# Gated cross-attention block followed by a routed mixture-of-experts feed-forward

A Trainium2 kernel in raw Bass, and a series of changes to it. Each change is traced through the code, then its result is given.

The kernel runs one instruction stream per engine and orders them with counted semaphores only. A software-pipelined loop over the batch rows computes scores, softmax and values: the tensor engine fills the PSUM banks `psA`, `psB`, `psO` and `psY`, and the scalar and vector engines empty them. `invert(b)` divides the value sums by the denominators into `oT`, `output(b)` projects `oT` into `psY`, and `add_residual(b)` adds the result to `xr`. `logits`, `choose`, `ranks` and `place` give each token an expert and a row number, and Pool scatters the rows to DRAM. A second phase fetches the rows tile by tile, applies the two expert matrices with `up`, `gate` and `down`, and stores each row at its token's place.

## The inputs

The reference program's inputs, by name, type and shape:

~~~text
x: float32 [16, 256, 128]
ctx_1024: float32 [16, 64, 128]
mask_1x1xSxS2_ik0: int32 [1, 1, 256, 64]
g_xattn: float32 [1]
g_ffn: float32 [1]
L0_xattn_wq: float32 [128, 128]
L0_xattn_bq: float32 [128]
L0_xattn_wk: float32 [128, 128]
L0_xattn_bk: float32 [128]
L0_xattn_wv: float32 [128, 128]
L0_xattn_bv: float32 [128]
L0_xattn_wo: float32 [128, 128]
L0_xattn_bo: float32 [128]
L0_ffn_router_w: float32 [128, 8]
L0_ffn_router_b: float32 [8]
L0_ffn_w1: float32 [8, 128, 1024]
L0_ffn_b1: float32 [8, 1024]
L0_ffn_w2: float32 [8, 512, 128]
L0_ffn_b2: float32 [8, 128]
~~~

## The kernel

This version passes the check below. Parts that the changes do not touch are left out, as marked.

~~~python
from contextlib import ExitStack
import concourse.bass as bass
from concourse import mybir
ALU = mybir.AluOpType
ACT = mybir.ActivationFunctionType
AX = mybir.AxisListType
F32 = mybir.dt.float32
F32R = mybir.dt.float32r
BF16 = mybir.dt.bfloat16
I32 = mybir.dt.int32
P = 128
MASKED = -(2.0 ** 100)
def need(eng, sem, value):
    if isinstance(value, int) and value <= 0:
        return
    eng.wait_ge(sem, value)
def gated_xattn_moe(nc, x, ctx_in, mask, g_xattn, g_ffn, wq, bq, wk, bk, wv, bv, wo, bo,
                    router_w, router_b, w1, b1, w2, b2, out):
    B, S, D = x.shape
    C = ctx_in.shape[1]
    H = 16
    DK = D // H
    E = router_w.shape[1]
    F2 = w1.shape[2]
    F = F2 // 2
    FB = F // P
    TB = S // P
    T = B * TB
    N = B * S
    G = 4
    HG = H // G
    SLOT = P // G
    H2 = H // 2
    PAIRS = H // 2
    SCALE = float(DK) ** -0.5
    EPS = 1e-5
    CH = 4
    CT = T // CH
    NF = 4
    FP = NF // 2
    SG = 4
    KB = B // 2
    ROW = 2 * D + 8
    REGION = N + P
    FT = T + E - 1
    SPARE = FT - T
    ROWS = E * REGION + SPARE * P
    NO_TOKEN = 2 * N
    GT = 4 * TB
    GROUPS = [(0, 3), (3, 6), (6, 9), (9, 11), (11, 13), (13, 16)]
    LAST_GROUP = len(GROUPS) - 1
    EARLY = 3
    ET = GROUPS[EARLY][1] * TB
# ... lines 54 to 59 left out
    LATE = B - 4
# ... lines 61 to 64 left out
    routed = nc.dram_tensor("routed_rows", (ROWS, ROW), F32, kind="Internal").ap()
    pad_block = routed[E * REGION:E * REGION + P, :].rearrange("(a b) r -> a (b r)", a=16)
    out_rows = out.rearrange("b s d -> (b s) d")
    with ExitStack() as stack:
        def sb(name, shape, dt=F32):
            return stack.enter_context(nc.sbuf_tensor("sb_" + name, shape, dt))
        def sem(name):
            return stack.enter_context(nc.semaphore(name))
# ... lines 73 to 156 left out
        NR = T1
# ... lines 158 to 182 left out
        def bank(name, n=1):
            return stack.enter_context(nc.psum_tensor("ps_" + name, [P, n * 512], F32))
# ... lines 185 to 199 left out
        k_psum, k_evac, k4_ready, k8_act, k8_dve = (
            sem(n) for n in ("k_psum", "k_evac", "k4_ready", "k8_act", "k8_dve"))
        one_ready, qm_pool = sem("one_ready"), sem("qm_pool")
        v_psum, v_ready, v_zero, wv_swapped = sem("v_psum"), sem("v_ready"), sem("v_zero"), sem("wv_swapped")
        tanh_done, bv_ready, bo_psum, bo_sum, bo_ready, b1_turned, b1_ready, b2_ready = (
            sem(n) for n in ("tanh_done", "bv_ready", "bo_psum", "bo_sum", "bo_ready", "b1_turned", "b1_ready", "b2_ready"))
        stats_done, rstd_ready, xh_dve, xh_act = (sem(n) for n in ("stats_done", "rstd_ready", "xh_dve", "xh_act"))
        rstd_step, rstd2_step = sem("rstd_step"), sem("rstd2_step")
        t_psum, t_evac, q_psum, q_ready, qm_ready = (
            sem(n) for n in ("t_psum", "t_evac", "q_psum", "q_ready", "qm_ready"))
        a_psum, a_max, shift_hi, shift_ready, shift_psum, sm_ready = (
            sem(n) for n in ("a_psum", "a_max", "shift_hi", "shift_ready", "shift_psum", "sm_ready"))
        b_psum, p_ready, pv_done, inv_ready, o_ready = (
            sem(n) for n in ("b_psum", "p_ready", "pv_done", "inv_ready", "o_ready"))
        wo_psum, xb_ready, x2_ready, st2_done, mv2_ready, rstd2_ready, h_ready = (
            sem(n) for n in ("wo_psum", "xb_ready", "x2_ready", "st2_done", "mv2_ready", "rstd2_ready", "h_ready"))
        sigmoid_set = sem("sigmoid_set")
        t2_psum, t2_evac, lg_psum, lg_ready = (sem(n) for n in ("t2_psum", "t2_evac", "lg_psum", "lg_ready"))
        route_dve, onehot_ready, rank_psum, rank_read, region_ready, pos_ready, scattered = (
            sem(n) for n in ("route_dve", "onehot_ready", "rank_psum", "rank_read", "region_ready", "pos_ready", "scattered"))
        table_dve, table1_ready, table_ready, pad_ready, padded = (
            sem(n) for n in ("table_dve", "table1_ready", "table_ready", "pad_ready", "padded"))
        scattered1, w1_act = sem("scattered1"), sem("w1_act")
        row_in = [sem(f"row_in{k}") for k in range(NR)]
        stored = [sem(f"stored{k}") for k in range(NR)]
# ... lines 225 to 228 left out
        W_IN = 8 * 16
        W_PARTS = 4
        W_BIG = (2 * W_PARTS + 1) * 16
        IDENT = 2
        CONSTANTS = 14
        FIRST = -1
        def streamed(b):
            return NF <= b < B
        def turned_by(b):
            return FP + b - NF + 1
        def in_pair(b):
            return b // 2 + 1 if b < NF else turned_by(b)
        def up_bank(k):
            return (psA[:, 0:512], psB[3][:, :])[k]
        def gate_bank(k):
            return (psA[:, 512:1024], psB[2][:, :])[k]
        def turn2_bank(b):
            return psB[1] if b < B - 2 else psB[0]
        def rank_bank(n):
            return psB[2] if n < LAST_GROUP else psB[0]
        def has(b):
            return 0 <= b < B
        block = stack.enter_context(nc.Block())
# ... lines 252 to 280 left out
            def fetch(u, k):
                need(sp, stored[k], 16 * u)
                r = sp.value_load(tile_row[0:1, bass.ds(NR * u + k, 1)], min_val=0, max_val=ROWS - P)
                sp.dma_start(fr[:, k, :], routed[bass.ds(r, P), :]).then_inc(row_in[k], 16)
# ... lines 285 to 300 left out
        def _(pool):
# ... lines 302 to 323 left out
            def rstd(c):
                t0, t1 = c * SG, (c + 1) * SG
                pool.wait_ge(stats_done, 2 * t1)
                need(pool, rstd_ready, 2 * c)
                pool.tensor_scalar(neg1[:, 0:SG], mv1[:, t0:t1, 0], -1.0, None, ALU.mult).then_inc(rstd_step, 1)
                pool.tensor_scalar(ve1[:, 0:SG], mv1[:, t0:t1, 1], EPS, None, ALU.add).then_inc(rstd_step, 1)
                pool.wait_ge(rstd_step, 2 * c + 2)
                pool.tensor_tensor(rstd1[:, t0:t1], ve1[:, 0:SG], minus_half[:, 0:SG], ALU.pow).then_inc(rstd_ready, 1)
                pool.wait_ge(rstd_ready, 2 * c + 1)
                pool.tensor_tensor(nmr1[:, t0:t1], neg1[:, 0:SG], rstd1[:, t0:t1], ALU.mult).then_inc(rstd_ready, 1)
            def add_bias(b):
                pool.wait_ge(bo_ready, 1)
                pool.wait_ge(t_psum, in_pair(b))
                pool.tensor_tensor(xr[:, b * TB:(b + 1) * TB, 0:D], xr[:, b * TB:(b + 1) * TB, 0:D],
                                   bo_g[:, None, :].to_broadcast([P, TB, D]), ALU.add).then_inc(xb_ready, 1)
            def queries(b):
                pool.wait_ge(q_ready, in_pair(b))
                pool.tensor_copy(qm[:, b, :], qT[:, b, :]).then_inc(qm_pool, 1)
            def scatter(t):
# ... lines 343 to 345 left out
                pool.indirect_dma_start(
                    routed[:, :], bass.IndirectOffsetOnAxis(ap=pos[:, t:t + 1], axis=0),
                    xr[:, t, :], None, bounds_check=ROWS - 1, oob_is_err=True)\
                    .then_inc(scattered1 if t < ET else scattered, 16)
            def rstd_2(b):
                par = b % 2
                pool.wait_ge(mv2_ready, TB * (b + 1))
                need(pool, h_ready, TB * (b - 1))
                need(pool, rstd2_ready, 2 * b)
                pool.tensor_scalar(neg2[:, :], mv2[:, par, :, 0], -1.0, None, ALU.mult).then_inc(rstd2_step, 1)
                pool.tensor_scalar(ve2[:, :], mv2[:, par, :, 1], EPS, None, ALU.add).then_inc(rstd2_step, 1)
                pool.wait_ge(rstd2_step, 2 * b + 2)
                pool.tensor_tensor(rstd2[:, par, :], ve2[:, :], minus_half[:, 0:TB], ALU.pow).then_inc(rstd2_ready, 1)
                pool.wait_ge(rstd2_ready, 2 * b + 1)
                pool.tensor_tensor(nmr2[:, par, :], neg2[:, :], rstd2[:, par, :], ALU.mult).then_inc(rstd2_ready, 1)
            for c in range(4):
                rstd(c)
# ... lines 363 to 365 left out
            for i in range(0, B):
                room = 3 if i in (B - 4, B - 3) else 2
                if i < B - 1 and sent < ready:
                    pool.wait_ge(b_psum, G * (i + 1))
                    scatter(sent)
                    sent += 1
# ... lines 372 to 377 left out
                if i == B - 1:
                    pool.wait_ge(p_ready, G * (B - 1) + 1)
                while sent < ready and room:
                    scatter(sent)
# ... lines 382 to 399 left out
            def residual(t):
                e = pool.value_load(tile_expert[0:1, t:t + 1], min_val=0, max_val=E - 1)
                k = t % NR
                pool.wait_ge(row_in[k], 16 * (t // NR + 1))
                pool.tensor_tensor(fr[:, k, 0:D], fr[:, k, 0:D],
                                   b2_g[:, bass.ds(e, 1), :].rearrange("p o d -> p (o d)"), ALU.add).then_inc(res_ready, 1)
            def store(t):
                u, k = t // NR, t % NR
                pool.wait_ge(fo_ready[k], u + 1)
                pool.indirect_dma_start(
                    out_rows, bass.IndirectOffsetOnAxis(ap=fr[:, k, 2 * D:2 * D + 1].bitcast(I32), axis=0),
                    fo[:, k, :], None, bounds_check=N - 1, oob_is_err=False).then_inc(stored[k], 16)
# ... lines 412 to 441 left out
        def _(act):
            act.dma_start(mask_i[:, :, :], mask.rearrange("a b (t p) c -> p (a b t) c", p=P)).then_inc(mask_sem, 16)
            act.dma_start(b_k[:, :], bk.rearrange("(d o) -> d o", o=1)).then_inc(wk_sem, 16)
            act.dma_start(w_q[:, :], wq).then_inc(wqk_sem, 16)
            act.dma_start(b_q[:, :], bq.rearrange("(d o) -> d o", o=1)).then_inc(wqk_sem, 16)
            def values_in(c):
# ... lines 448 to 455 left out
            def normalize(j):
                act.wait_ge(rstd_ready, 2 * (j + 1))
                for k in range(1, 4, 2):
                    t = 4 * j + k
                    act.activation(xh[:, j % 2, k, :], xr[:, t, 0:D], ACT.Identity, bias=nmr1[:, t:t + 1],
                                   scale=rstd1[:, t:t + 1]).then_inc(xh_act, 1)
# ... lines 462 to 468 left out
            def turn_out(j):
                act.wait_ge(t_psum, j + 1)
                act.activation(turned[:, j % 2, :], (psO, psY)[j % 2][:, :], ACT.Copy).then_inc(t_evac, 1)
            def rows_out(b):
                act.wait_ge(t_psum, turned_by(b))
                act.wait_ge(q_psum, turned_by(b) - 2)
                act.activation(turned[:, b % 2, 0:S], psB[1][:, S:2 * S], ACT.Copy).then_inc(t_evac, 1)
            def queries(j):
                act.wait_ge(q_psum, j + 1)
                act.activation(qT[:, 2 * j:2 * j + 2, :].rearrange("p b s -> p (b s)"),
                               (psA, psO)[j % 2][:, 0:512], ACT.Identity, bias=b_q[:, 0:1]).then_inc(q_ready, 1)
            def queries_out(b):
                act.wait_ge(q_psum, turned_by(b))
                act.activation(qT[:, b, :], psB[0][:, S:2 * S], ACT.Identity, bias=b_q[:, 0:1]).then_inc(q_ready, 1)
            def keys(c):
                act.wait_ge(k_psum, c + 1)
                act.activation(kT[:, KB * c:KB * c + KB, :].rearrange("p b c -> p (b c)"), psA[:, c * 512:(c + 1) * 512],
                               ACT.Identity, bias=b_k[:, 0:1]).then_inc(k_evac, 1)
            def keys8(c, h):
                act.wait_ge(k_evac, c + 1)
                act.wait_ge(const_dve, 4)
                act.activation(k8[:, KB * c:KB * c + KB, h, :], kT[:, KB * c:KB * c + KB, :], ACT.Copy,
                               scale=head8[:, h:h + 1]).then_inc(k8_act, 1)
            act.wait_ge(ctx_psum, 2)
            act.activation(ctxT[:, 8:16, :, :],
                           psY[:, :].rearrange("p (b c) -> p b c", b=8)[:, :, None, :].to_broadcast([P, 8, 2, C]), ACT.Copy).then_inc(ctx_evac1, 1)
            act.wait_ge(wk_sem, 32)
            keys(0)
# ... lines 497 to 515 left out
            def exps(i):
                need(act, pv_done, i)
                if i == 0:
                    act.wait_ge(k4_ready, 2 * HG)
                    act.wait_ge(k8_dve, H2)
                for g in range(G):
                    act.wait_ge(b_psum, G * i + g + 1)
                    act.activation(pT[:, g, :, :].rearrange("p a s -> p (a s)"), psB[g][:, :], ACT.Exp, scale=SCALE)\
                        .then_inc(p_ready, 1)
            def norm2(b):
                par = b % 2
# ... lines 527 to 531 left out
            def logits_out(b):
                act.wait_ge(lg_psum, b + 1)
                if streamed(logits_at[b] + 3):
                    act.wait_ge(q_psum, turned_by(logits_at[b] + 3))
                act.activation(lg_raw[:, TB * b:TB * (b + 1), :].rearrange("p t e -> p (t e)"), psB[0][:, 0:TB * E], ACT.Copy)\
                    .then_inc(lg_ready, 1)
            def turn2_out(b):
                act.wait_ge(t2_psum, b + 1)
                need(act, lg_psum, b - 1)
                if streamed(b + 6):
                    act.wait_ge(t_psum, turned_by(b + 6))
                act.activation(h2T[:, b % 2, :], turn2_bank(b)[:, 0:S], ACT.Copy).then_inc(t2_evac, 1)
            def shifts(b):
                act.wait_ge(shift_psum, b + 1)
                need(act, b_psum, G * (b - 1))
                act.activation(sm[:, b % 2, :], psY16[:, 0:S], ACT.Copy).then_inc(sm_ready, 1)
# ... lines 548 to 566 left out
            def weights(t):
                k = t % 2
                e = act.value_load(tile_expert[0:1, t:t + 1], min_val=0, max_val=E - 1)
                need(act, a_psum2, t - 1)
                act.activation(w_1s[:, k, 0:F], w_1[:, bass.ds(e, 1), 0:F].rearrange("p o f -> p (o f)"), ACT.Copy)\
                    .then_inc(w1_act, 1)
            def rows(t):
                k = t % 2
                act.wait_ge(fx_psum, t + 1)
                need(act, a_psum2, t - 1)
                act.activation(fxT[:, k, :], psB[1][:, 0:P], ACT.Copy).then_inc(fx_ready, 1)
# ... lines 578 to 618 left out
        def _(dve):
# ... lines 620 to 637 left out
            dve.wait_ge(const_dve, 5)
            dve.tensor_tensor(of_head[:, :], of_slot[:, 0:HG], of_slot[:, HG:2 * HG], ALU.add).then_inc(const_dve, 1)
            dve.memset(shift[:, :, :], 0.0).then_inc(shift_zero, 1)
            dve.wait_ge(const_dve, 7)
            dve.tensor_copy(shift_cols[:, :, :].rearrange("p k (a c) -> p (k a) c", c=C),
                            of_head[:, :, None].to_broadcast([P, HG, C])).then_inc(const_dve, 1)
            dve.wait_ge(const_pool, CONSTANTS)
            dve.tensor_copy(rev_expert[:, :], rev_int[:, :]).then_inc(const_dve, 1)
# ... lines 646 to 648 left out
            dve.tensor_copy(ctxT[:, 0:8, :, :],
                            psO[:, :].rearrange("p (b c) -> p b c", b=8)[:, :, None, :].to_broadcast([P, 8, 2, C])).then_inc(ctx_evac, 1)
            dve.wait_ge(mask_sem, 16)
            dve.tensor_scalar(mask_b[:, :, :, :], mask_i[:, :, None, :].to_broadcast([P, TB, 2, C]), 0.0, MASKED,
                              ALU.is_equal, ALU.mult).then_inc(mask_dve, 1)
            def statistics(c):
                t0, t1 = c * SG, (c + 1) * SG
                dve.wait_ge(x_in[t0 // CT], 16)
                need(dve, stats_done, 2 * t0)
                for t in range(t0, t1):
                    dve.bn_stats(stats[:, t - t0, :], xr[:, t, 0:D]).then_inc(stats_done, 1)
                dve.wait_ge(stats_done, t0 + t1)
                for t in range(t0, t1):
                    dve.bn_aggr(mv1[:, t, :], stats[:, t - t0, :]).then_inc(stats_done, 1)
            def queries(j):
                dve.wait_ge(q_ready, j + 1)
                dve.tensor_copy(qm[:, 2 * j:2 * j + 2, :], qT[:, 2 * j:2 * j + 2, :]).then_inc(qm_ready, 1)
            def normalize(j):
                dve.wait_ge(rstd_ready, 2 * j + 1)
                for k in range(0, 4, 2):
                    t = 4 * j + k
                    dve.tensor_scalar(xh[:, j % 2, k, :], xr[:, t, 0:D], mv1[:, t, 0:1], rstd1[:, t:t + 1],
                                      ALU.subtract, ALU.mult).then_inc(xh_dve, 1)
            def keys4(c, h):
                dve.wait_ge(k_evac, c + 1)
                dve.tensor_scalar(k4[:, KB * c:KB * c + KB, h, :], kT[:, KB * c:KB * c + KB, :], head4[:, h:h + 1], None,
                                  ALU.mult).then_inc(k4_ready, 1)
            def keys8(c, h):
                dve.wait_ge(k_evac, c + 1)
                dve.tensor_scalar(k8[:, KB * c:KB * c + KB, h, :], kT[:, KB * c:KB * c + KB, :], head8[:, h:h + 1], None,
                                  ALU.mult).then_inc(k8_dve, 1)
            statistics(0)
            dve.wait_ge(wv_sem, 16)
# ... lines 682 to 699 left out
            keys4(1, 0)
            def biases():
                dve.wait_ge(w_in, W_IN)
                dve.tensor_copy(b_vb[:, :], b_v[:, 0:1].to_broadcast([P, P])).then_inc(bv_ready, 1)
            def output_bias():
                dve.wait_ge(bo_psum, 1)
                dve.tensor_tensor(bo_g[:, :], psO[:, P:2 * P], b_o[:, :], ALU.add).then_inc(bo_sum, 1)
                dve.tensor_copy(b1T[:, :, :].rearrange("p e k -> p (e k)"), psO[:, 0:E * F2 // P])\
                    .then_inc(b1_ready, 1)
                dve.wait_ge(bo_sum, 1)
                dve.wait_ge(tanh_done, 1)
                dve.tensor_scalar(bo_g[:, :], bo_g[:, :], tanh_g[:, 0:1], None, ALU.mult).then_inc(bo_ready, 1)
            dve.wait_ge(const_dve, 12)
            def invert(b):
                dve.wait_ge(pv_done, b + 1)
                need(dve, o_ready, b)
                dve.reciprocal(inv[:, :], psO[:, S:2 * S]).then_inc(inv_ready, 1)
                dve.wait_ge(inv_ready, b + 1)
                need(dve, wo_psum, b)
                dve.tensor_tensor(oT[:, :], psO[:, 0:S], inv[:, :], ALU.mult).then_inc(o_ready, 1)
            def maximum(b, t):
                dve.wait_ge(a_psum, TB * b + t + 1)
                dve.tensor_reduce(top[:, b % 2, t, :], psA[:, :].rearrange("p (h k) -> p h k", k=C), AX.X,
                                  ALU.max).then_inc(a_max, 1)
            def add_residual(b):
                dve.wait_ge(wo_psum, b + 1)
                dve.wait_ge(xb_ready, b + 1)
                dve.scalar_tensor_tensor(out=xr[:, TB * b:TB * (b + 1), 0:D],
                                         in0=psY[:, 0:S].rearrange("p (t d) -> p t d", d=D),
                                         scalar=tanh_g[:, 0:1], in1=xr[:, TB * b:TB * (b + 1), 0:D],
                                         op0=ALU.mult, op1=ALU.add).then_inc(x2_ready, 1)
            def statistics2(b):
                dve.wait_ge(x2_ready, b + 1)
                for k in range(TB):
                    dve.bn_stats(st2[:, k, :], xr[:, TB * b + k, 0:D]).then_inc(st2_done, 1)
            def moments2(b):
                dve.wait_ge(st2_done, TB * (b + 1))
                need(dve, rstd2_ready, 2 * (b - 1))
                for k in range(TB):
                    dve.bn_aggr(mv2[:, b % 2, k, :], st2[:, k, :]).then_inc(mv2_ready, 1)
            def shift_high(b):
                dve.wait_ge(a_max, TB * (b + 1))
                need(dve, shift_psum, b)
                if b == 0:
                    dve.wait_ge(shift_zero, 1)
                dve.tensor_scalar(shift_parts[:, :, :, 0:HG], tops[:, b % 2, :, :, :], -1.0, None, ALU.mult)\
                    .then_inc(shift_hi, 1)
            def shift_low(b):
                dve.wait_ge(shift_hi, b + 1)
                dve.scalar_tensor_tensor(out=shift_parts[:, :, :, HG:2 * HG], in0=tops[:, b % 2, :, :, :], scalar=-1.0,
                                         in1=shift_parts[:, :, :, 0:HG], op0=ALU.mult, op1=ALU.subtract)\
                    .then_inc(shift_ready, 1)
            def choose(n):
                b0, b_end = GROUPS[n]
                t0, t1 = b0 * TB, b_end * TB
                nt = t1 - t0
                r = 7 * n
                dve.wait_ge(lg_ready, b_end)
                dve.tensor_tensor(lg[:, 0:nt, :], lg_raw[:, t0:t1, :], b_r[:, None, :].to_broadcast([P, nt, E]), ALU.add)\
                    .then_inc(route_dve, 1)
                dve.wait_ge(route_dve, r + 1)
                dve.tensor_reduce(lmax[:, 0:nt], lg[:, 0:nt, :], AX.X, ALU.max).then_inc(route_dve, 1)
                dve.wait_ge(route_dve, r + 2)
                dve.tensor_tensor(leq[:, 0:nt, :], lg[:, 0:nt, :], lmax[:, 0:nt, None].to_broadcast([P, nt, E]),
                                  ALU.is_equal).then_inc(route_dve, 1)
                dve.wait_ge(route_dve, r + 3)
                dve.tensor_tensor(lrev[:, 0:nt, :], leq[:, 0:nt, :], rev_expert[:, None, :].to_broadcast([P, nt, E]),
                                  ALU.mult).then_inc(route_dve, 1)
                dve.wait_ge(route_dve, r + 4)
                dve.tensor_reduce(lbest[:, 0:nt], lrev[:, 0:nt, :], AX.X, ALU.max).then_inc(route_dve, 1)
                dve.wait_ge(route_dve, r + 5)
                dve.tensor_tensor(onehot[:, t0:t1, :], lrev[:, 0:nt, :], lbest[:, 0:nt, None].to_broadcast([P, nt, E]),
                                  ALU.is_equal).then_inc(onehot_ready, 1)
            def place(n):
                b0, b_end = GROUPS[n]
                t0, t1 = b0 * TB, b_end * TB
                nt = t1 - t0
                r = 7 * n
                dve.wait_ge(rank_psum, n + 1)
                need(dve, region_ready, n)
                dve.tensor_tensor(slot[:, 0:nt, :], rank_bank(n)[:, 0:nt * E].rearrange("p (t e) -> p t e", e=E),
                                  region0[:, None, :].to_broadcast([P, nt, E]), ALU.add).then_inc(route_dve, 1)
                dve.wait_ge(route_dve, r + 6)
                dve.tensor_tensor(region0[:, :], rank_bank(n)[:, nt * E:(nt + 1) * E], region0[:, :], ALU.add)\
                    .then_inc(region_ready, 1)
                dve.tensor_tensor(slot1[:, 0:nt, :], slot[:, 0:nt, :], onehot[:, t0:t1, :], ALU.mult).then_inc(route_dve, 1)
                dve.wait_ge(route_dve, r + 7)
                with nc.allow_low_precision(reason="row numbers: integers below 2**24"):
                    dve.tensor_reduce(pos[:, t0:t1], slot1[:, 0:nt, :], AX.X, ALU.add).then_inc(pos_ready, 1)
            for i in range(FIRST, B - 1):
# ... lines 790 to 793 left out
                if i == FIRST:
                    queries(1)
                    biases()
                if i == 0:
                    output_bias()
                    statistics(3)
                if has(i - 1):
                    add_residual(i - 1)
                    statistics2(i - 1)
                    moments2(i - 1)
                for n, (b0, b_end) in enumerate(GROUPS):
                    if place_at[n] == i:
                        place(n)
                if has(i + 1):
                    maximum(i + 1, 1)
                if has(i + 1):
                    shift_high(i + 1)
                    shift_low(i + 1)
                if i == FIRST:
                    for h in range(1, HG):
                        keys4(1, h)
                    for h in range(HG, H2):
                        keys8(1, h)
                if 0 <= i < 4:
                    statistics(4 + i)
                for n, (b0, b_end) in enumerate(GROUPS):
                    if choose_at[n] == i:
                        choose(n)
            chain = [0]
            def link(ins):
                chain[0] += 1
                ins.then_inc(table_dve, 1)
                dve.wait_ge(table_dve, chain[0])
            def first_table():
                link(dve.tensor_tensor(count_i, region0[0:1, :], region_first[0:1, :], ALU.subtract))
                link(dve.tensor_scalar(count_i, count_i, -P, None, ALU.bitwise_and))
                link(dve.tensor_copy(full, count_i))
# ... lines 831 to 853 left out
            def second_table():
                link(dve.tensor_tensor(past[:, :, :], tile_0[:, :, :], cum2[:, None, :].to_broadcast([1, T2, E]), ALU.is_ge))
                link(dve.tensor_tensor(jumps[:, :, :], past[:, :, :], jump2[:, None, :].to_broadcast([1, T2, E]), ALU.mult))
                link(dve.tensor_reduce(e_sum, past[:, :, :], AX.X, ALU.add))
            def second_rows():
                link(dve.tensor_reduce(r_sum, jumps[:, :, :], AX.X, ALU.add))
                dve.tensor_scalar(tile_expert[:, T1:FT], e_sum, float(E - 1), None, ALU.min).then_inc(table_ready, 1)
                dve.scalar_tensor_tensor(out=tile_row[:, T1:FT], in0=r_sum, scalar=taken[:, 0:1], in1=tile_0[:, :, 0],
                                         op0=ALU.add, op1=ALU.add).then_inc(table_ready, 1)
            def expert(t):
                return dve.value_load(tile_expert[0:1, t:t + 1], min_val=0, max_val=E - 1)
            def weights(t, e):
                k = t % 2
                f0 = F if t < T1 else 0
                need(dve, a_psum2, t - 1)
                dve.tensor_copy(w_1s[:, k, f0:], w_1[:, bass.ds(e, 1), f0:].rearrange("p o f -> p (o f)"))\
                    .then_inc(w1_ready, 1)
            def gate(t):
# ... lines 872 to 875 left out
                for f in range(FB):
                    dve.wait_ge(sig_ready, FB * t + f + 1)
                    dve.scalar_tensor_tensor(
                        out=hid[:, k, f * P:(f + 1) * P], in0=up_bank(k)[:, f * P:(f + 1) * P],
                        scalar=b1T[:, bass.ds(e, 1), f:f + 1].rearrange("p o f -> p (o f)"),
                        in1=sig[:, k, f * P:(f + 1) * P], op0=ALU.add, op1=ALU.mult).then_inc(hid_ready, 1)
            def finish(t):
                k = t % NR
# ... lines 884 to 886 left out
                dve.scalar_tensor_tensor(out=fo[:, k, :], in0=(psO, psY)[t % 2][:, 0:D], scalar=tanh_g[:, 1:2],
                                         in1=fr[:, k, 0:D], op0=ALU.mult, op1=ALU.add).then_inc(fo_ready[k], 1)
            invert(B - 2)
            first_table()
# ... lines 891 to 929 left out
        def _(pe):
# ... lines 931 to 936 left out
            def project_keys(c):
                pe.wait_ge((ctx_evac, ctx_evac1)[c], 1)
                pe.matmul(psA[:, c * 512:(c + 1) * 512], w_k[:, :], ctxT[:, 8 * c:8 * c + 8, 0, :],
                          start=True, stop=True).then_inc(k_psum, 1)
            pe.wait_ge(wk_sem, 32)
            project_keys(0)
# ... lines 943 to 948 left out
            project_keys(1)
            def turn_in(j):
                pe.wait_ge(xh_dve, 2 * (j + 1))
                pe.wait_ge(xh_act, 2 * (j + 1))
                for k in range(4):
                    last = pe.transpose((psO, psY)[j % 2][:, k * P:(k + 1) * P], xh[:, j % 2, k, :], ident[:, :])
                last.then_inc(t_psum, 1)
            def project(j):
                pe.wait_ge(t_evac, j + 1)
                pe.wait_ge(k_evac, 1)
                pe.matmul((psA, psO)[j % 2][:, 0:512], w_q[:, :], turned[:, j % 2, :], start=True, stop=True)\
                    .then_inc(q_psum, 1)
            def project_values(c):
                if c == 0:
                    pe.wait_ge(wv_swapped, 2)
                if c == 3:
                    pe.wait_ge(mask_evac, 1)
                for k in range(4):
                    last = pe.matmul(psB[c][:, k * D:(k + 1) * D], ctxT[:, 4 * c + k, :, :].rearrange("p r c -> p (r c)"),
                                     w_vp[:, :], start=True, stop=True)
                last.then_inc(v_psum, 1)
            def biases():
                pe.wait_ge(w_in, W_IN)
                pe.wait_ge(bv_ready, 1)
                pe.wait_ge(q_ready, FP)
                pe.transpose(psO[:, 0:E * F2 // P], b1_in_rows[:, :], ident[0:E * F2 // P, 0:E * F2 // P])
                pe.matmul(psO[:, P:2 * P], b_vb[:, :], w_o[:, :], start=True, stop=True).then_inc(bo_psum, 1)
            def turn_rows(b):
                pe.wait_ge(xh_act, 2 * turned_by(b))
                pe.wait_ge(p_ready, G * (b - 4) + 2)
                for k in range(TB):
                    last = pe.transpose(psB[1][:, S + k * P:S + (k + 1) * P], xh[:, b % 2, k, :], ident[:, :])
                last.then_inc(t_psum, 1)
            def project_rows(b):
                pe.wait_ge(t_evac, turned_by(b))
                pe.wait_ge(p_ready, G * (b - 3) + 1)
                pe.matmul(psB[0][:, S:2 * S], w_q[:, :], turned[:, b % 2, 0:S], start=True, stop=True).then_inc(q_psum, 1)
            def maxima(b, t):
                need(pe, a_max, TB * b + t)
                if b < NF:
                    pe.wait_ge(qm_ready, b // 2 + 1)
                else:
                    pe.wait_ge(qm_pool, b - NF + 1)
                pe.wait_ge(k8_act, HG * (b // KB + 1))
                pe.wait_ge(k8_dve, HG * (b // KB + 1))
                for hf in range(2):
                    r = slice(C * hf, C * hf + C)
                    pe.matmul(psA[:, hf * 512:(hf + 1) * 512], qm[r, b, t * P:(t + 1) * P],
                              k8[r, b, :, :].rearrange("p h k -> p (h k)"), start=True, stop=False,
                              tile_position=(C * hf, 0))
                for hf in range(2):
                    r = slice(C * hf, C * hf + C)
                    last = pe.matmul(psA[:, hf * 512:(hf + 1) * 512], maskT[r, t * P:(t + 1) * P],
                                     identb[r, None, C * hf:C * hf + C].to_broadcast([C, H2, C]), start=False, stop=True,
                                     tile_position=(C * hf, 0))
                last.then_inc(a_psum, 1)
            def scores(b):
                need(pe, p_ready, G * b)
                need(pe, lg_ready, sum(at < b for at in logits_at.values()))
                need(pe, t2_evac, b - 2)
                need(pe, region_ready, sum(at < b for at in place_at))
                if b == 0:
                    pe.wait_ge(v_ready, 8)
                if streamed(b + 2):
                    pe.wait_ge(q_ready, turned_by(b + 2))
                if streamed(b + 3):
                    pe.wait_ge(t_evac, turned_by(b + 3))
                pe.wait_ge(q_ready, in_pair(b))
                pe.wait_ge(k4_ready, HG * (b // KB + 1))
                for k in range(2):
                    for g in (3, 0, 2, 1):
                        r = slice(SLOT * g, SLOT * g + SLOT)
                        pe.matmul(psB[g][:, k * S:(k + 1) * S], k4[r, b, 2 * k:2 * k + 2, :].rearrange("p h k -> p (h k)"),
                                  qT[r, b, :], start=(k == 0), stop=False, tile_position=(SLOT * g, 0),
                                  skip_group_check=True)
            def masks(b):
                for g in range(G):
                    r = slice(C * (g % 2), C * (g % 2) + C)
                    pe.matmul(psB[g][:, :], key_cols[r, :], maskT[r, None, :].to_broadcast([C, 2, S]), start=False, stop=False,
                              tile_position=(C * (g % 2), 0), skip_group_check=True)
            def subtract_maxima(b):
                pe.wait_ge(sm_ready, b + 1)
                for k in range(2):
                    for g in range(G):
                        r = slice(SLOT * g, SLOT * g + SLOT)
                        last = pe.matmul(psB[g][:, k * S:(k + 1) * S], shift_cols[r, k, :], sm[r, b % 2, :], start=False,
                                         stop=(k == 1), tile_position=(SLOT * g, 0), skip_group_check=True)
                        if k == 1:
                            last.then_inc(b_psum, 1)
            def values(b, c):
                pe.wait_ge(p_ready, G * (b + 1))
                need(pe, o_ready, b)
                if b == 0:
                    pe.wait_ge(one_ready, 5)
                    pe.wait_ge(bo_sum, 1)
                    pe.wait_ge(b1_ready, 1)
                for k in range(2):
                    for g in range(G):
                        c0 = 32 - 32 * k
                        kept = (v_st[:, b, g, c0:c0 + 32], v_one[:, c0:c0 + 32])[c]
                        last = pe.matmul(psO[SLOT * g:SLOT * g + SLOT, c * S:(c + 1) * S], kept, pT[:, g, k, :],
                                         start=(k == 0), stop=(k == 1), tile_position=(0, SLOT * g))
                return last
            def output(b):
                pe.wait_ge(o_ready, b + 1)
                need(pe, sm_ready, min(b + 2, B))
                if b == B - 1:
                    pe.wait_ge(x2_ready, b)
                for t in range(TB):
                    last = pe.matmul(psY[:, t * D:(t + 1) * D], oT[:, t * P:(t + 1) * P], w_o[:, :], start=True, stop=True)
                last.then_inc(wo_psum, 1)
            def turn2(b):
                pe.wait_ge(h_ready, TB * (b + 1))
                need(pe, p_ready, min(G * (b + 2) + 2, G * B))
                if b >= B - 2:
                    pe.wait_ge(lg_ready, b)
                for k in range(TB):
                    last = pe.transpose(turn2_bank(b)[:, k * P:(k + 1) * P], xr[:, TB * b + k, D:2 * D], ident[:, :])
                last.then_inc(t2_psum, 1)
            def logits(b):
                pe.wait_ge(t2_evac, b + 1)
                need(pe, p_ready, min(G * logits_at[b] + 1, G * B))
                need(pe, lg_ready, b)
                for k in range(TB):
                    last = pe.matmul(psB[0][:, k * E:(k + 1) * E], h2T[:, b % 2, k * P:(k + 1) * P], w_r[:, :],
                                     start=True, stop=True)
                last.then_inc(lg_psum, 1)
            def ranks(n):
                b0, b_end = GROUPS[n]
                t0, t1 = b0 * TB, b_end * TB
                nt = t1 - t0
                pe.wait_ge(onehot_ready, n + 1)
                need(pe, region_ready, n)
                need(pe, p_ready, min(G * place_at[n] + 3, G * B))
                if n == LAST_GROUP:
                    pe.wait_ge(lg_ready, B)
                pe.matmul(rank_bank(n)[:, 0:nt * E], before[:, :], onehot[:, t0:t1, :], start=True, stop=False,
                          skip_group_check=True)
                for k in range(nt):
                    w = nt - k
                    last = pe.matmul(rank_bank(n)[:, (k + 1) * E:(nt + 1) * E], ones_b[:, :],
                                     onehot[:, t0 + k:t0 + k + 1, :].to_broadcast([P, w, E]), start=False, stop=(k == nt - 1),
                                     skip_group_check=True)
                last.then_inc(rank_psum, 1)
            def shifts(b):
                pe.wait_ge(shift_ready, b + 1)
                need(pe, x2_ready, b - 1)
                for t in range(TB):
                    last = pe.transpose(psY16[:, t * P:(t + 1) * P], shift[:, t, :], identb[:, :])
                last.then_inc(shift_psum, 1)
            def spins(n, into):
                for k in range(n):
                    pe.matmul(into[:, 0:512], identb[:, :], identb[:, None, :].to_broadcast([P, 4, P]), start=True, stop=True)
            pe.wait_ge(wqk_sem, 32)
            turn_in(0)
            project_values(0)
            project(0)
            turn_in(1)
            project_values(1)
            project_values(2)
            pe.wait_ge(mask_evac, 1)
            pe.wait_ge(k_evac, 2)
            maxima(0, 0)
            project(1)
            project_values(3)
            pe.wait_ge(const_dve, 12)
            pe.wait_ge(const_pool, CONSTANTS)
            for i in range(FIRST, B):
                if has(i):
                    subtract_maxima(i)
                if has(i - 1):
                    output(i - 1)
                if has(i - 3) and logits_at[i - 3] == i:
                    logits(i - 3)
                if streamed(i + 3):
                    project_rows(i + 3)
                if has(i - 2):
                    turn2(i - 2)
                if streamed(i + 4):
                    turn_rows(i + 4)
                if has(i + 1):
                    maxima(i + 1, 1)
                for n, (b0, b_end) in enumerate(GROUPS):
                    if place_at[n] == i:
                        ranks(n)
                if has(i):
                    values(i, 1)
                    values(i, 0).then_inc(pv_done, 1)
                if has(i - 2) and logits_at[i - 2] == i:
                    logits(i - 2)
                if has(i + 1):
                    scores(i + 1)
                    masks(i + 1)
                    shifts(i + 1)
                if i == FIRST:
                    biases()
                if has(i + 2):
                    maxima(i + 2, 0)
            pe.wait_ge(table1_ready, 2)
            pe.wait_ge(w_big, W_BIG)
            def turn(t):
                j = t % NR
                pe.wait_ge(row_in[j], 16 * (t // NR + 1))
                need(pe, fx_ready, t)
                if t == 0:
                    pe.wait_ge(t2_evac, B - 2)
                pe.transpose(psB[1][:, 0:P], fr[:, j, D:2 * D], ident[:, :]).then_inc(fx_psum, 1)
            def up(t):
# ... lines 1157 to 1165 left out
                for c, done in ((1, g_psum), (0, a_psum2)):
                    for f in range(FB):
                        o = c * F + f * P
                        last = pe.matmul((up_bank, gate_bank)[c](k)[:, f * P:(f + 1) * P], w_1s[:, k, o:o + P], fxT[:, k, :], start=True, stop=True)
                    last.then_inc(done, 1)
            def down(t):
                k = t % 2
                e = pe.value_load(tile_expert[0:1, t:t + 1], min_val=0, max_val=E - 1)
                if t == 0:
                    pe.wait_ge(o_ready, B)
                if t == 1:
                    pe.wait_ge(x2_ready, B)
                if t >= 2:
                    pe.wait_ge(fo_ready[(t - 2) % NR], (t - 2) // NR + 1)
                for f in range(FB):
                    pe.wait_ge(hid_ready, FB * t + f + 1)
                    last = pe.matmul((psO, psY)[k][:, 0:D], hid[:, k, f * P:(f + 1) * P],
                                     w_2[:, bass.ds(e, 1), f:f + 1, :], start=(f == 0), stop=(f == FB - 1))
                last.then_inc(y_psum, 1)
# ... lines 1185 to 1209 left out
_INS = ['x', 'ctx_1024', 'mask_1x1xSxS2_ik0', 'g_xattn', 'g_ffn', 'L0_xattn_wq', 'L0_xattn_bq', 'L0_xattn_wk',
        'L0_xattn_bk', 'L0_xattn_wv', 'L0_xattn_bv', 'L0_xattn_wo', 'L0_xattn_bo', 'L0_ffn_router_w',
        'L0_ffn_router_b', 'L0_ffn_w1', 'L0_ffn_b1', 'L0_ffn_w2', 'L0_ffn_b2']
def kernel(**inputs):
# ... lines 1214 to 1219 left out
    for name in _INS:
        a = _np.ascontiguousarray(inputs[name])
        arrays[f"in_{name}_dram"] = a
        args.append(nc.dram_tensor(f"in_{name}_dram", a.shape, _mybir.dt.from_np(a.dtype), kind="ExternalInput").ap())
    shape = inputs['x'].shape
    out = nc.dram_tensor("out_0_dram", shape, _mybir.dt.float32, kind="ExternalOutput").ap()
# ... lines 1226 to 1229 left out
~~~

## The check

Each version is built for the chip and then run in the instruction-level simulator with its race detector on. The run must end, and the outputs must be finite and agree with the reference within bounds. A version can fail by a data race (a PSUM bank conflict among them), a semaphore race, a deadlock, NaN or inf, wrong values, a read of memory that it has not written, or a refusal by the build. The simulator fills memory that was never written with NaN and refuses most reads of bytes that still belong to an earlier tile.

## Change 1, to the kernel above

This one passes the check and is taken as given; some later changes start from it.

~~~diff
--- before.py
+++ after.py
@@ -712,11 +712,13 @@
             dve.wait_ge(const_dve, 12)
             def invert(b):
                 dve.wait_ge(pv_done, b + 1)
-                need(dve, o_ready, b)
-                dve.reciprocal(inv[:, :], psO[:, S:2 * S]).then_inc(inv_ready, 1)
-                dve.wait_ge(inv_ready, b + 1)
-                need(dve, wo_psum, b)
-                dve.tensor_tensor(oT[:, :], psO[:, 0:S], inv[:, :], ALU.mult).then_inc(o_ready, 1)
+                need(dve, o_ready, TB * b)
+                for t in range(TB):
+                    q = slice(t * P, (t + 1) * P)
+                    dve.reciprocal(inv[:, q], psO[:, S + t * P:S + (t + 1) * P]).then_inc(inv_ready, 1)
+                    dve.wait_ge(inv_ready, TB * b + t + 1)
+                    need(dve, wo_psum, b)
+                    dve.tensor_tensor(oT[:, q], psO[:, q], inv[:, q], ALU.mult).then_inc(o_ready, 1)
             def maximum(b, t):
                 dve.wait_ge(a_psum, TB * b + t + 1)
                 dve.tensor_reduce(top[:, b % 2, t, :], psA[:, :].rearrange("p (h k) -> p h k", k=C), AX.X,
@@ -802,13 +804,16 @@
                     statistics2(i - 1)
                     moments2(i - 1)
                 for n, (b0, b_end) in enumerate(GROUPS):
-                    if place_at[n] == i:
-                        place(n)
+                    if choose_at[n] == i and b_end <= LATE:
+                        choose(n)
                 if has(i + 1):
                     maximum(i + 1, 1)
                 if has(i + 1):
                     shift_high(i + 1)
                     shift_low(i + 1)
+                for n, (b0, b_end) in enumerate(GROUPS):
+                    if place_at[n] == i:
+                        place(n)
                 if i == FIRST:
                     for h in range(1, HG):
                         keys4(1, h)
@@ -817,7 +822,7 @@
                 if 0 <= i < 4:
                     statistics(4 + i)
                 for n, (b0, b_end) in enumerate(GROUPS):
-                    if choose_at[n] == i:
+                    if choose_at[n] == i and b_end > LATE:
                         choose(n)
             chain = [0]
             def link(ins):
@@ -1037,7 +1042,7 @@
                             last.then_inc(b_psum, 1)
             def values(b, c):
                 pe.wait_ge(p_ready, G * (b + 1))
-                need(pe, o_ready, b)
+                need(pe, o_ready, TB * b)
                 if b == 0:
                     pe.wait_ge(one_ready, 5)
                     pe.wait_ge(bo_sum, 1)
@@ -1055,6 +1060,7 @@
                 if b == B - 1:
                     pe.wait_ge(x2_ready, b)
                 for t in range(TB):
+                    pe.wait_ge(o_ready, TB * b + t + 1)
                     last = pe.matmul(psY[:, t * D:(t + 1) * D], oT[:, t * P:(t + 1) * P], w_o[:, :], start=True, stop=True)
                 last.then_inc(wo_psum, 1)
             def turn2(b):
@@ -1172,7 +1178,7 @@
                 k = t % 2
                 e = pe.value_load(tile_expert[0:1, t:t + 1], min_val=0, max_val=E - 1)
                 if t == 0:
-                    pe.wait_ge(o_ready, B)
+                    pe.wait_ge(o_ready, TB * B)
                 if t == 1:
                     pe.wait_ge(x2_ready, B)
                 if t >= 2:
~~~

## Change 2, on top of change 1

~~~diff
--- before.py
+++ after.py
@@ -1055,7 +1055,6 @@
                                          start=(k == 0), stop=(k == 1), tile_position=(0, SLOT * g))
                 return last
             def output(b):
-                pe.wait_ge(o_ready, b + 1)
                 need(pe, sm_ready, min(b + 2, B))
                 if b == B - 1:
                     pe.wait_ge(x2_ready, b)
~~~

The change removes the wait for o_ready at b + 1 from the head of output(b), leaving the wait inside the loop over tiles. Two things are to be checked: whether the wait for TB * b + t + 1 covers the columns of oT that each matmul reads, and whether each write of psY in output(b) is ordered behind the earlier readers of psY.

In `invert(b)` the multiply of tile t writes `oT[:, q]`, columns t * P to (t + 1) * P, and adds 1 to `o_ready`. Two batch rows fill the 512 columns of `project`, so S = 256 and TB = 2, and that multiply makes addition number 2b + t + 1. The vector queue is strict FIFO, so a count of `TB * b + t + 1` shows that this multiply has finished. The matmul of tile t reads exactly `oT[:, t * P:(t + 1) * P]`. The loop's first wait asks for 2b + 1, which is never less than the removed b + 1, and only waits stood between the two.

In the loop `psY` has two earlier readers to respect; those of the prologue lie behind the waits of `project_keys(1)` and `project(1)`. The scalar engine's `shifts` copies `psY16`, and `need(pe, sm_ready, min(b + 2, B))` still covers it. The vector engine's `add_residual(b - 1)` reads `psY[:, 0:S]` and adds to `x2_ready`. For b below B - 1, the tensor queue issues `shifts(b + 1)` in the iteration before `output(b)`, and that call waits for `x2_ready` at b. For b = B - 1 the same wait stands inside `output`. Both places hold.

Verdict: it passes the check.

Result: the version passed the check.

## Change 3, on top of change 1

~~~diff
--- before.py
+++ after.py
@@ -822,7 +822,7 @@
                 if 0 <= i < 4:
                     statistics(4 + i)
                 for n, (b0, b_end) in enumerate(GROUPS):
-                    if choose_at[n] == i and b_end > LATE:
+                    if choose_at[n] == i:
                         choose(n)
             chain = [0]
             def link(ins):
@@ -1042,7 +1042,7 @@
                             last.then_inc(b_psum, 1)
             def values(b, c):
                 pe.wait_ge(p_ready, G * (b + 1))
-                need(pe, o_ready, TB * b)
+                need(pe, o_ready, b)
                 if b == 0:
                     pe.wait_ge(one_ready, 5)
                     pe.wait_ge(bo_sum, 1)
~~~

The change removes the LATE condition from the later choose loop only, and lowers the o_ready threshold in values from TB * b to b. Two things are to be checked: whether each group runs choose(n) exactly once, so that route_dve and onehot_ready match their waits, and whether values(b) overwrites psO only after both tiles of invert(b - 1) have read it.

The head loop runs `choose(n)` where `choose_at[n] == i and b_end <= LATE`. LATE is B - 4 = 12, so it takes groups 0 to 3, whose `b_end` are 3, 6, 9 and 11. The tail loop now asks only `choose_at[n] == i`, so in the same iteration each of these groups runs again.

`choose(0)` has r = 0 and adds five to `route_dve`. On the second pass the count already stands at 5. Its first instruction writes `lg[:, 0:nt, :]`, the wait for `r + 1` asks for 1 and passes at once, and `tensor_reduce` reads `lg` with nothing behind the write. The Trainium skill's page "VectorE: DVE Perf Modes" states that the DRAIN does not make a same-engine read-after-write safe. This is a data race on `lg`. The rewritten values equal the old ones, so this read alone would not harm a chip. The surplus counts could: `onehot_ready` reaches 2 after group 0, the value `ranks(1)` takes for group 1, but that comes later.

The lowered threshold is covered: `output(b - 1)` stands ahead of `values(b)` and waits for `TB * b` at its last tile.

Verdict: it fails with a data race.

Result: the version failed with a data race.

~~~text
RaceCondition: Single-core race (core 0)
READ(sb_lg) without proper synchronization with prior op WRITE(sb_lg) which is DVE instruction #193, but this READ is only synchronized with DVE instructions through #191.
Prior Instruction I-4854 : DVE TensorTensor wait:S[lg_ready]>=3 out=[dt.float32@sb_lg_set:[[64, 128], [1, 48]]] in=[dt.float32@sb_lg_raw_set:[[256, 128], [1, 48]], dt.float32@sb_b_r_set:[[8, 128], [0, 6], [1, 8]]] op=AluOpType.add  update:S[route_dve]++1
Current Instruction I-4856 : DVE TensorReduce wait:S[route_dve]>=1 out=[dt.float32@sb_lmax_set:[[8, 128], [1, 6]]] in=[dt.float32@sb_lg_set:[[64, 128], [8, 6], [1, 8]]] op=AluOpType.max axis=AxisListType.X  update:S[route_dve]++1
~~~

## Change 4, to the kernel above

~~~diff
--- before.py
+++ after.py
@@ -1109,12 +1109,22 @@
             pe.wait_ge(mask_evac, 1)
             pe.wait_ge(k_evac, 2)
             maxima(0, 0)
-            project(1)
+            project_values(1)
+            maxima(0, 1)
+            project_values(2)
             project_values(3)
+            turn_in(1)
             pe.wait_ge(const_dve, 12)
             pe.wait_ge(const_pool, CONSTANTS)
-            for i in range(FIRST, B):
-                if has(i):
+            shifts(0)
+            scores(0)
+            masks(0)
+            subtract_maxima(0)
+            maxima(1, 0)
+            project(1)
+            biases()
+            for i in range(0, B):
+                if i > 0:
                     subtract_maxima(i)
                 if has(i - 1):
                     output(i - 1)
@@ -1124,7 +1134,7 @@
                     project_rows(i + 3)
                 if has(i - 2):
                     turn2(i - 2)
-                if streamed(i + 4):
+                if i > 0 and streamed(i + 4):
                     turn_rows(i + 4)
                 if has(i + 1):
                     maxima(i + 1, 1)
@@ -1133,6 +1143,8 @@
                         ranks(n)
                 if has(i):
                     values(i, 1)
+                    if i == 0:
+                        turn_rows(NF)
                     values(i, 0).then_inc(pv_done, 1)
                 if has(i - 2) and logits_at[i - 2] == i:
                     logits(i - 2)
@@ -1140,8 +1152,6 @@
                     scores(i + 1)
                     masks(i + 1)
                     shifts(i + 1)
-                if i == FIRST:
-                    biases()
                 if has(i + 2):
                     maxima(i + 2, 0)
             pe.wait_ge(table1_ready, 2)
@@ -1172,7 +1182,7 @@
                 k = t % 2
                 e = pe.value_load(tile_expert[0:1, t:t + 1], min_val=0, max_val=E - 1)
                 if t == 0:
-                    pe.wait_ge(o_ready, B)
+                    pe.wait_ge(o_ready, TB * B)
                 if t == 1:
                     pe.wait_ge(x2_ready, B)
                 if t >= 2:
~~~

The change reorders the tensor engine's prologue, unrolls the FIRST iteration into it, issues turn_rows(NF) between the two values calls, and raises down(0)'s o_ready threshold to TB * B. Two things are to be checked: whether turn_in and project_values run once per index, so that t_psum and v_psum match their waits, and whether o_ready can reach TB * B.

The lines above the hunk still issue `turn_in(1)`, `project_values(1)` and `project_values(2)` ahead of `maxima(0, 0)`. The hunk issues all three again, so each runs twice.

The first pass brings `v_psum` to 3, which announces `psB[1]` as complete, so the copy of V out of that bank, reported by `v_ready`, is released. DMA and GpSimd cannot reach PSUM, so the scalar or vector engine makes that copy. The second `project_values(1)` writes all of `psB[1]` again. Its own waits exist only for c == 0 and c == 3, and `maxima(0, 0)` in front of it waits on queries and keys: `qm_ready`, `k8_act`, `k8_dve`. The tensor queue first waits on `v_ready` in `scores(0)`, further down. The rewrite and the copy's read meet in one bank without an order, which is a bank conflict.

A second fault is `t_psum`: it reaches 3 with the repeated `turn_in(1)`, the count `rows_out(4)` takes for `turn_rows(4)`. A third is `o_ready`: `invert` adds once per b, 16 in all, against `TB * B` = 32. That wait stands behind the whole loop, so the bank is met first.

Verdict: it fails with a data race.

Result: the version failed with a data race.

~~~text
PsumBankConflict: PSUM bank conflict (core 0): Activation READ(ps_B1) and the earlier PE WRITE(ps_B1) both use PSUM bank 3, partitions 0-31, and nothing orders them: the earlier instruction is PE instruction #41 and engine Activation is only synchronized with PE instructions through #29. Two engines may not access one 2048-byte PSUM bank within the same 32-partition quadrant at the same time, reads included and whether or not their bytes overlap (here partitions 0-127 on PE and 0-63 on Activation): the bank is one single-ported RAM per partition and the hardware does not arbitrate. On trn2 the NEFF runs to completion and NRT reports TRAINIUM_NC_ERROR_TYPE_PSUM_COLLISION (NRT_EXEC_COMPLETED_WITH_ERR, code 1004), a colliding read can return corrupted data and a colliding Activation or DVE write is mostly dropped; measured for every pairing of a PE write, an Activation read or write and a DVE read or write in one block, clean across quadrants and across banks. Order the two with a semaphore wait, or put them on different banks. (neuron-cc's scheduler fences such pairs, in a pass concourse does not run; Tile serializes the accesses to each PSUM bank.)
[cut]
~~~
